# A change to a kernel

A Trainium2 kernel in Tile. Each change is traced through the code before it is run; then its result is given, and at the end why.

## The inputs

From the reference program:

~~~python
kernel_name = 'mk_hybrid_d2_jaxref_r8_632e92'
~~~

The reference program's inputs, by name, type and shape:

~~~text
L0_attn_a_X: float32 [2, 1024, 256]
L0_attn_a_Wq: float32 [256, 512]
L0_attn_a_Wk: float32 [256, 256]
L0_attn_a_Wv: float32 [256, 256]
L0_attn_a_Wo: float32 [512, 256]
L0_attn_b_Wq: float32 [256, 256]
L0_attn_b_Wk: float32 [256, 64]
L0_attn_b_Wv: float32 [256, 64]
L0_attn_b_Wproj: float32 [256, 256]
L0_ffn_W1: float32 [512, 256]
L0_ffn_b1: float32 [512]
L0_ffn_W2: float32 [512, 512]
L0_ffn_b2: float32 [512]
L0_ffn_W3: float32 [256, 512]
L0_ffn_b3: float32 [256]
L1_attn_a_Wq: float32 [256, 512]
L1_attn_a_Wk: float32 [256, 128]
L1_attn_a_Wv: float32 [256, 64]
L1_attn_a_Wo: float32 [256, 256]
L1_attn_a_lq1: float32 [16, 16]
L1_attn_a_lq2: float32 [16, 16]
L1_attn_a_lk1: float32 [16, 16]
L1_attn_a_lk2: float32 [16, 16]
L1_attn_a_rms_w: float32 [16]
L1_attn_b_Wq: float32 [256, 256]
L1_attn_b_Wk: float32 [256, 256]
L1_attn_b_Wv: float32 [256, 256]
L1_attn_b_Wo: float32 [256, 256]
L1_attn_b_Wbeta: float32 [256, 16]
L1_attn_b_ln_w: float32 [16, 16]
L1_attn_b_ln_b: float32 [16, 16]
L1_attn_b_Wg1: float32 [256, 16]
L1_attn_b_Wg2: float32 [16, 256]
L1_attn_b_norm_w: float32 [256]
L1_ffn_gate_W_packed: int32 [2048, 128]
L1_ffn_gate_scales: float32 [2048, 8]
L1_ffn_up_W_packed: int32 [2048, 128]
L1_ffn_up_scales: float32 [2048, 8]
L1_ffn_down_W_packed: int32 [256, 1024]
L1_ffn_down_scales: float32 [256, 64]
~~~

## The kernel

This version passes the check below. Parts that the changes do not touch are left out, as marked.

~~~python
import math
from contextlib import ExitStack
import numpy as np
import concourse.bass as bass
import concourse.tile as tile
from concourse import mybir
from concourse.masks import make_identity
F32 = mybir.dt.float32
I32 = mybir.dt.int32
BF16 = mybir.dt.bfloat16
AF = mybir.ActivationFunctionType
ALU = mybir.AluOpType
# ... lines 13 to 15 left out
B, T, C = 2, 1024, 256
NT = B * T
P = 128
NTT = NT // P
NB = T // P
# ... lines 21 to 30 left out
def interleave_into(out, a, b):
    interleave([lambda x=x: out.append(x) for x in a], [lambda x=x: out.append(x) for x in b])
class Net:
    def __init__(self, ctx, tc, ins):
        self.tc, self.nc, self.ins = tc, tc.nc, ins
        self._flip = 0
        self.const = ctx.enter_context(tc.tile_pool(name="const", bufs=1))
# ... lines 38 to 44 left out
    def make_constants(self):
        nc, const = self.nc, self.const
        self.ident = const.tile([P, P], F32, name="ident")
# ... lines 48 to 75 left out
    def load_w(self, pool, name, parts, engine=None):
        kc = parts[0].shape[0] // P
        n = sum(p.shape[1] for p in parts)
        w = pool.tile([P, kc, n], F32, name=name)
        at = 0
# ... lines 81 to 106 left out
    def layernorm_T(self, pool, work, psum, by_parity=False):
        nc = self.nc
        xT = pool.tile([P, 2, NT], F32, name="xnT")
        for b in range(B):
            st = work.tile([P, NB, 6], F32, tag="ln_st", name="ln_st")
            mv = work.tile([P, NB, 2], F32, tag="ln_mv", name="ln_mv")
# ... lines 113 to 118 left out
            for i in range(0, NB, 2):
                pt = psum.tile([P, 2, 2 * P], F32, tag="ln_t", name="ln_t")
                for j in range(2):
                    xn = work.tile([P, C], F32, tag="ln_xn", name="ln_xn")
# ... lines 123 to 126 left out
                    for kc in range(2):
                        src = xn[:, kc::2] if by_parity else xn[:, kc * P : (kc + 1) * P]
# ... lines 129 to 150 left out
    def layernorm_stats(self, work, tiles):
        nc = self.nc
        st = work.tile([P, B, 6], F32, tag="ln_st", name="ln_st")
        mv = work.tile([P, B, 2], F32, tag="ln_mv", name="ln_mv")
        for b, tt in enumerate(tiles):
            nc.vector.bn_stats(st[:, b, :], self.x[:, tt, :])
            nc.vector.bn_aggr(mv[:, b, :], st[:, b, :])
        mean = mv[:, :, 0]
        nc.gpsimd.tensor_scalar(mean, mean, -1.0, 1.0, ALU.mult, ALU.mult)
        return mv
    def layernorm_apply(self, work, tiles, mv, bufs=2):
        nc = self.nc
        rstd = self.rsqrt(work, mv[:, :, 1], 1.0, 1e-5, "ln")
        xn = work.tile([P, B, C], F32, tag="ln_xn", name="ln_xn", bufs=bufs)
        for b, tt in enumerate(tiles):
            nc.gpsimd.tensor_scalar(
                xn[:, b], self.x[:, tt, :], mv[:, b, 0:1], rstd[:, b : b + 1],
                ALU.add, ALU.mult,
            )
        return xn
    def layernorm_rows(self, work, tiles):
        return self.layernorm_apply(work, tiles, self.layernorm_stats(work, tiles))
    def layernorm_turn(self, work, pt, xn, by_parity, on_vector=False):
        nc = self.nc
        for b in range(B):
            for kc in range(2):
                src = xn[:, b, kc::2] if by_parity else xn[:, b, kc * P : (kc + 1) * P]
                nc.tensor.transpose(pt[:, kc, b * P : (b + 1) * P], src, self.ident)
        xT = work.tile([P, 2, B * P], F32, tag="xT", name="xT")
        if on_vector:
            nc.vector.tensor_scalar_mul(xT, pt, -1.0)
        else:
            nc.scalar.activation(xT, pt, AF.Copy, scale=-1.0)
        return xT
    def project(self, out, xT, tt, w, lo, hi):
        n = w.shape[1]
        for kc in range(n):
            self.nc.tensor.matmul(
                out, xT[:, kc, tt * P : (tt + 1) * P], w[:, kc, lo:hi],
                start=(kc == 0), stop=(kc == n - 1),
            )
    def add_projected(self, psum, work, y, i, tt, wo, bufs, bufs_t):
        nc = self.nc
        n = wo.shape[1]
        pt = psum.tile([P, 4, P], F32, tag="tp", name="yt_ps", bufs=bufs_t)
        for j in range(n):
            nc.tensor.transpose(pt[:, j, :], y[:, i, j * P : (j + 1) * P], self.ident)
        yT = work.tile([P, n, P], F32, tag="yT", name="yT")
        self.copy(yT, pt[:, 0:n, :])
        po = psum.tile([P, C], F32, tag="proj", name="po", bufs=bufs)
        for j in range(n):
            nc.tensor.matmul(po, yT[:, j, :], wo[:, j, :], start=(j == 0), stop=(j == n - 1))
        nc.vector.tensor_tensor(self.x[:, tt, :], self.x[:, tt, :], po, ALU.add)
    def rope(self, work, src, heads, d, cos, sin, halves, adds, tag, bufs=1):
# ... lines 205 to 207 left out
        s3 = src.rearrange("p (h d) -> p h d", d=d)
        nc.vector.tensor_tensor(
            t1, s3, cos.unsqueeze(1).to_broadcast([P, heads, d]), ALU.mult
        )
        for j in range(2):
            if halves:
                here = slice(j * d // 2, (j + 1) * d // 2)
                there = slice((1 - j) * d // 2, (2 - j) * d // 2)
            else:
                here, there = slice(j, d, 2), slice(1 - j, d, 2)
            nc.vector.tensor_tensor(
                t2[:, :, here], s3[:, :, there],
                sin[:, here].unsqueeze(1).to_broadcast([P, heads, d // 2]), ALU.mult,
            )
        for out, view in adds:
            nc.gpsimd.tensor_tensor(out, view(t1), view(t2), ALU.add)
# ... lines 224 to 229 stand in the diff
        for w in weights:
            at += w
            upto = round(len(pieces) * at / total)
            out.append(pieces[done:upto])
            done = upto
        return out
    def token_inputs(self, work, bank, tiles, made):
        def stats():
            made["mv"] = self.layernorm_stats(work, tiles)
        def rows():
            made["xn"] = self.layernorm_apply(work, tiles, made["mv"])
        def turn():
# ... lines 242 to 248 stand in the diff
            work = ctx.enter_context(tc.tile_pool(name="a_work", bufs=2))
            ps = ctx.enter_context(tc.tile_pool(name="a_ps", bufs=1, space=PSUM))
            ones = big.tile([P, 32], F32, name="ones")
            nc.gpsimd.memset(ones, 1.0)
            ctx.enter_context(self.in_order())
# ... lines 254 to 289 stand in the diff
        NH, NKV, HD = 16, 8, 32
# ... lines 291 to 305 stand in the diff
                            "p (s r) d -> p s r d", r=2)) for u in range(2)], "rq", 2)
        def keys(j, made):
# ... lines 308 to 330 stand in the diff
                nc.tensor.matmul(
                    po, shared["yT"][:, n, j * P : (j + 1) * P], wo[:, n, :],
                    start=(n == 0), stop=(n == 3),
                )
            xs = self.x[:, b * NB + 4 * c + j, :]
            nc.vector.tensor_tensor(xs, xs, po, ALU.add)
        def round_(u, r, kb):
            own = type("round", (), {})()
            q0 = max(512 * c, kb * P)
            m, off = 512 * (c + 1) - q0, q0 - 512 * c
            own.columns, own.last = m, kb == end
            def scores():
                pr = own.pr = work.tile([P, 4, 512], F32, tag="pr", name="pr", bufs=4)
                tiles = [
                    ps.tile([P, 2, 512], F32, tag="s", name="s", bufs=2) for _ in range(2)
                ]
# ... lines 347 to 353 stand in the diff
                for h in range(2):
                    nc.scalar.activation(
                        halves[h], tiles[h][:, :, 0:m], AF.Tanh, scale=1.0 / (16.0 * 50.0)
                    )
                for h in range(2):
                    nc.scalar.activation(halves[h], halves[h], AF.Exp, scale=50.0)
                    if kb >= 4 * c:
                        d = halves[h][:, :, 0:P]
                        nc.gpsimd.affine_select(
                            out=d, in_=d, compare_op=ALU.is_ge, fill=0.0, base=0,
                            pattern=[[0, 2], [1, P]], channel_multiplier=-1,
                        )
            def weigh():
                if kb == 0:
                    shared["py"] = ps.tile([P, 512], F32, tag="py", name="py")
                    shared["first"] = own.pr
# ... lines 370 to 376 stand in the diff
                    acc = shared["acc"] = work.tile(
                        [P, 4, 512], F32, tag="acc", name="acc", bufs=1
                    )
                    first = shared["first"]
                    nc.vector.tensor_tensor(
                        acc[:, :, off:512], first[:, :, off:512], pr[:, :, off:512], ALU.add
                    )
                    if off > 0:
                        nc.vector.tensor_copy(acc[:, :, 0:off], first[:, :, 0:off])
                elif kb > 1:
# ... lines 387 to 396 stand in the diff
                        start=True, stop=True,
                    )
                sums = work.tile([P, 16, 32], F32, tag="tns", name="turned", bufs=1)
                nc.vector.transpose(sums.rearrange("p n d -> p (n d)"), sm)
                rec = work.tile([P, 16], F32, tag="rec", name="rec")
                nc.vector.reciprocal(rec, sums[:, :, 0])
                nc.vector.tensor_tensor(
                    own.turned, own.turned, rec.unsqueeze(2).to_broadcast([P, 16, 32]), ALU.mult
                )
                nc.vector.transpose(
                    shared["yT"][:, 2 * u + r, :], own.turned.rearrange("p n d -> p (n d)")
                )
            own.scores, own.weigh, own.finish = scores, weigh, finish
            return own
        chunk = type("chunk", (), {})()
# ... lines 412 to 428 stand in the diff
        with ExitStack() as ctx:
            big = ctx.enter_context(tc.tile_pool(name="f_big", bufs=1))
            work = ctx.enter_context(tc.tile_pool(name="f_work", bufs=2))
            ps = ctx.enter_context(tc.tile_pool(name="f_ps", bufs=2, space=PSUM))
            xT = self.layernorm_T(big, work, ps)
            for c in range(4):
                cols = slice(c * 512, (c + 1) * 512)
                h1 = work.tile([P, 4, 512], F32, tag="h1", name="h1")
                h2 = work.tile([P, 4, 512], F32, tag="h2", name="h2")
                for src, at, n, w, bias, dst in (
                    (xT, cols, 2, w1, b1, h1), (h1, slice(0, 512), 4, w2, b2, h2),
                ):
                    for m in range(4):
                        ph = ps.tile([P, 512], F32, tag="ph", name="ph", bufs=3)
                        for kc in range(n):
                            nc.tensor.matmul(
                                ph, w[:, kc, m * P : (m + 1) * P], src[:, kc, at],
                                start=(kc == 0), stop=(kc == n - 1),
                            )
                        nc.scalar.activation(dst[:, m, :], ph, AF.Relu, bias=bias[:, m : m + 1])
                for j in range(4):
                    tt = 4 * c + j
                    po = ps.tile([P, C], F32, tag="po", name="po")
                    for kc in range(4):
                        nc.tensor.matmul(
                            po, h2[:, kc, j * P : (j + 1) * P], w3[:, kc, :],
                            start=(kc == 0), stop=(kc == 3),
                        )
                    xs = self.x[:, tt, :]
                    nc.vector.tensor_tensor(xs, xs, po, ALU.add)
                    nc.gpsimd.tensor_tensor(xs, xs, b3, ALU.add)
    def attn_b(self, w, wo, cos, sin):
        nc, tc = self.nc, self.tc
        lead = 10
        with ExitStack() as ctx:
            big = ctx.enter_context(tc.tile_pool(name="b_big", bufs=1))
            work = ctx.enter_context(tc.tile_pool(name="b_work", bufs=2))
            ps = ctx.enter_context(tc.tile_pool(name="b_ps", bufs=1, space=PSUM))
# ... lines 467 to 476 left out
            pools = (ps, big, work, w, wo, cos, sin, kpad, mask)
            chunks = []
            for b in range(B):
                kT = big.tile([P, T], F32, tag="kT", name="kT", bufs=2)
                v = big.tile([P, NB, 4, 32], F32, tag="v", name="v", bufs=2)
                nc.gpsimd.memset(v[:, :, :, 16:32], 1.0)
                chunks += [self.attn_b_chunk(pools, b, c, kT, v, qpad[c]) for c in range(2)]
            for step in chunks[0].inputs:
                step()
            quads, rounds, turns, fill = [], [], {}, {}
            def add(n, step):
                fill.setdefault(n, []).append(step)
            for n, chunk in enumerate(chunks):
                at = len(quads)
                size = len(chunk.quads)
                inputs = chunks[n + 1].inputs if n + 1 < len(chunks) else []
# ... lines 493 to 501 left out
            for n in range(max(fill) + 1):
                pieces = fill.get(n, [])
                here, last = (
# ... lines 505 to 519 left out
    def attn_b_chunk(self, pools, b, c, kT, v, qk):
        nc = self.nc
        ps, big, work, w, wo, cos, sin, kpad, mask = pools
        HD = 16
# ... lines 524 to 527 left out
        bank = psum
# ... lines 529 to 550 left out
        def turn_keys(j):
            i = 4 * c + j
            pt = bank("kt_ps")[:, 0:P]
            nc.tensor.transpose(pt, kpad[i % 2], self.ident)
            nc.scalar.copy(kT[:, i * P : (i + 1) * P], pt)
        def turn_queries(j):
            pt = bank("qt_ps").rearrange("p (t q) -> p t q", q=P)
            for t in range(4):
                nc.tensor.transpose(pt[:, t, :], qk[:, j, t], self.ident)
            nc.scalar.copy(shared["qT"][:, :, j * P : (j + 1) * P], pt)
        def highest(t, j, lo):
            i = 4 * c + j
            n = min(512, (i + 1) * P - lo)
            tiles = [psum("s1") for _ in range(4)]
            for g in range(4):
                rows = slice(32 * g, 32 * g + 32)
# ... lines 567 to 580 left out
        def turn(t):
            if c == 1:
                m = qk[:, :, t, :, HD]
                nc.vector.tensor_tensor(m, m, shared["nm2"][:, t], ALU.min)
            pt = bank("qm_ps").rearrange("p (j q) -> p j q", q=P)
            for j in range(4):
                nc.tensor.transpose(pt[:, j, :], qk[:, j, t], self.ident)
            qm = shared["qm"][t] = work.tile([P, 512], F32, tag="qmT", name="qmT", bufs=3)
            nc.scalar.copy(qm.rearrange("p (j q) -> p j q", q=P), pt)
        def round_(t, kb):
            own = type("round", (), {})()
            q0 = max(512 * c, kb * P)
            m, off = 512 * (c + 1) - q0, q0 - 512 * c
            def scores():
                pr = own.pr = work.tile([P, 4, 512], F32, tag="pr", name="pr", bufs=4)
                tiles = [psum("s2") for _ in range(4)]
                for g in range(4):
                    rows = slice(32 * g, 32 * g + 32)
# ... lines 599 to 610 left out
            def weigh():
                if kb == 0:
                    shared["py"] = ps.tile([P, 512], F32, tag="py", name="py")
                py = shared["py"]
                for g in range(4):
                    nc.tensor.matmul(
                        py[32 * g : 32 * g + 32, off:512], v[:, kb, g, :], own.pr[:, g, off:512],
                        start=(kb == 0), stop=(kb == end),
                    )
                if kb == end:
                    self.divide_by_sums(work, py, shared["yT"], t)
            own.scores, own.weigh = scores, weigh
            return own
        def output(j):
            po = bank("po")[:, 0:C]
            for u in range(2):
                nc.tensor.matmul(
                    po, shared["yT"][:, u, j * P : (j + 1) * P], wo[:, u, :],
                    start=(u == 0), stop=(u == 1),
                )
            xs = self.x[:, b * NB + 4 * c + j, :]
            nc.vector.tensor_tensor(xs, xs, po, ALU.add)
        chunk = type("chunk", (), {})()
        chunk.quads = [
            lambda t=t, j=j, lo=lo: highest(t, j, lo)
            for t in range(4) for j in range(4) for lo in range(0, (4 * c + j + 1) * P, 512)
        ]
        chunk.turns = [lambda t=t: turn(t) for t in range(4)]
        chunk.rounds = [round_(t, kb) for t in range(4) for kb in range(end + 1)]
        chunk.outputs = [lambda j=j: output(j) for j in range(4)]
        chunk.inputs = []
        for p in range(2):
            made = {}
# ... lines 644 to 651 left out
    def divide_by_sums(self, work, py, yT, t):
        nc = self.nc
        turned = work.tile([P, 16, 32], F32, tag="turned", name="turned")
# ... lines 655 to 659 left out
        at = 16 * (t % 2)
# ... lines 661 to 685 left out
    def attn_d_ffn1(self, w, wo, cos, sin, nlam, rms_w, deq):
        nc, tc = self.nc, self.tc
        NH, NKV, D = 16, 4, 16
        with ExitStack() as ctx:
            big = ctx.enter_context(tc.tile_pool(name="d_big", bufs=1))
            work = ctx.enter_context(tc.tile_pool(name="d_work", bufs=2))
            ps = ctx.enter_context(tc.tile_pool(name="d_ps", bufs=1, space=PSUM))
            self.ps = tc.alloc_tile_pool(name="d_ps0", bufs=1, space=PSUM)
# ... lines 694 to 711 left out
            kT = [big.tile([P, 2, T], F32, name=f"kT{b}") for b in range(B)]
# ... lines 713 to 716 left out
            at, pairs = {}, []
            def add(n, *steps):
                at.setdefault(max(n, -1), []).extend(steps)
            for i in range(NB):
# ... lines 721 to 734 left out
                stats, rows, turn, gate, gelu, up, down = self.ffn1_parts(ps, work, i, deq)
# ... lines 736 to 751 left out
            for n in range(max(at) + 1):
                if n == 16 * 4:
                    self.ps.release()
                    self.ps = tc.alloc_tile_pool(name="d_ps1", bufs=1, space=PSUM)
                    self.small = False
                fill = at.get(n, [])
                k = (len(fill) + 2) // 3, (2 * len(fill) + 2) // 3
                u, last, turned, weighed = (pair(n - j) for j in range(4))
# ... lines 760 to 780 left out
    def bank(self, ps, name):
        if self.small:
            self._flip ^= 1
            if self._flip:
                return self.ps.tile([P, 512], F32, tag="g", name=name)
        return ps.tile([P, 512], F32, tag="g", name=name)
    def attn_d_inputs(self, ps, work, tile_, i):
        def stats():
            tile_.mv = self.layernorm_stats(work, (i, NB + i))
        def rows():
            tile_.xn = self.layernorm_apply(work, (i, NB + i), tile_.mv, 1)
        def turn():
            pt = self.bank(ps, "ln_t").rearrange("p (k t) -> p k t", k=2)
            tile_.xT = self.layernorm_turn(work, pt, tile_.xn, False)
        return stats, rows, turn
    def attn_d_block(self, pools, tile_, b, qb, kT, v):
        nc = self.nc
        ps, work, w, cos, sin, half, nlam, neg_row = pools
        NH, NKV, D = 16, 4, 16
        nk = (qb + 1) * P
        here = slice(qb * P, nk)
        large = qb >= 4
        made, shared = {}, {}
        def bank(name):
            return self.bank(ps, name)
# ... lines 806 to 813 left out
        def queries():
            pq = bank("pq")
            self.project(pq, tile_.xT, b, w, 0, 512)
            qr = made["qr"] = work.tile([P, 4, NKV + 2, 32], F32, tag="qr", name="qr", bufs=1)
            roped(qr, pq, NH, lambda t: t.rearrange("p (g t) d -> p t g d", t=4))
        def keys():
            pkv = bank("pkv")
            self.project(pkv[:, 0:192], tile_.xT, b, w, 512, 704)
            kr = made["kr"] = work.tile([P, NKV + 2, 32], F32, tag="kr", name="kr", bufs=1)
            roped(kr, pkv[:, 0:128], NKV, lambda t: t)
            nc.scalar.copy(
                v[:, qb, :, 0:D], pkv[:, 128:192].rearrange("p (g d) -> p g d", d=D)
            )
        def turn_queries(a):
            if a == 0:
                made["q"] = work.tile([P, 2, 4, P], F32, tag="qT", name="qT")
            pt = bank("t_ps").rearrange("p (n q) -> p n q", q=P)
            for t in range(4):
                nc.tensor.transpose(pt[:, t, :], made["qr"][:, t, 2 * a : 2 * a + 4], self.ident)
            nc.scalar.activation(made["q"][:, a], pt, AF.Copy, scale=0.25)
        def turn_keys():
            pt = bank("t_ps").rearrange("p (n q) -> p n q", q=P)
            for a in range(2):
                nc.tensor.transpose(pt[:, a, :], made["kr"][:, 2 * a : 2 * a + 4], self.ident)
            for a in range(2):
                nc.vector.tensor_scalar_mul(kT[:, a, here], pt[:, a, :], half[:, a : a + 1])
# ... lines 840 to 922 left out
            def turn(h):
                dT = self.ps.tile(
                    [P, 512 if self.small else 1024], F32, tag="dT", name="dT"
                ).rearrange("p (n q) -> p n q", q=P)
                for kb in range(qb + 1):
                    nc.tensor.transpose(
                        dT[:, kb, :], own.p[h][0][:, kb * P : (kb + 1) * P], self.ident
                    )
                pT = work.tile([P, NB, P], F32, tag="pT", name="pT", bufs=4)
                nc.scalar.activation(pT[:, 0 : qb + 1, :], dT[:, 0 : qb + 1, :], AF.Exp)
                shared[t, s + h] = pT
# ... lines 934 to 936 left out
        def weigh(t):
            if t == 0:
                shared["py"] = ps.tile([P, 4, P], F32, tag="py", name="py")
            py = shared["py"]
            for kb in range(qb + 1):
                for g in range(4):
                    nc.tensor.matmul(
                        py[32 * g : 32 * g + 32, t, :], v[:, kb, g, :], shared[t, g][:, kb, :],
                        start=(kb == 0), stop=(kb == qb),
                    )
            if t == 3:
                if b == 0:
                    tile_.turned = work.tile(
                        [P, B, 4, 4, 32], F32, tag="turned", name="turned", bufs=1
                    )
                nc.vector.transpose(
                    tile_.turned[:, b].rearrange("p t n d -> p (t n d)"),
                    py.rearrange("p t q -> p (t q)"),
                )
# ... lines 956 to 1039 left out
        def stats():
            f.mv = self.layernorm_stats(work, (i, NB + i))
        def rows():
            f.xn = self.layernorm_apply(work, (i, NB + i), f.mv, 1)
        def turn():
            pt = self.bank(ps, "ln_t").rearrange("p (k t) -> p k t", k=2)
            f.xT = self.layernorm_turn(work, pt, f.xn, True)
            f.inter = work.tile([P, 16, B * P], F32, tag="inter", name="inter", bufs=1)
        def hidden(m2, w):
            ph = self.bank(ps, "ph").rearrange("p (j t) -> p j t", j=2)
            for j in range(2):
                m = 2 * m2 + j
                for kc in range(2):
                    nc.tensor.matmul(
                        ph[:, j, :], w[:, kc, m * P : (m + 1) * P], f.xT[:, kc, :],
                        start=(kc == 0), stop=(kc == 1),
                    )
            out = f.inter[:, 2 * m2 : 2 * m2 + 2, :]
            if w is wg:
                nc.scalar.copy(out, ph)
            else:
                nc.vector.tensor_tensor(out, out, ph, ALU.mult)
# ... lines 1062 to 1080 left out
    def ttt_ffn1(self, w, deq):
        nc, tc = self.nc, self.tc
        D = 16
        with ExitStack() as ctx:
            big = ctx.enter_context(tc.tile_pool(name="t_big", bufs=1))
            work = ctx.enter_context(tc.tile_pool(name="t_work", bufs=2))
            ps = ctx.enter_context(tc.tile_pool(name="t_ps", bufs=1, space=PSUM))
# ... lines 1088 to 1113 left out
            t.w2 = big.tile([P, 4, D], F32, name="w2")
# ... lines 1115 to 1140 left out
            for i in range(NB):
# ... lines 1142 to 1180 left out
                outputs = self.ttt_outputs(i, data, qh)
                last_ffn, ffn = ffn, self.ffn1_tile(i, deq)
# ... lines 1183 to 1185 left out
    def ttt_product(self, out, lhs, rhs, first, start_all=False):
# ... lines 1187 to 1193 left out
    def ttt_inputs(self, i):
        nc, t = self.nc, self.t
        big, work, ps, dram = t.pools
        w = t.w
        D = 16
# ... lines 1199 to 1203 left out
        def turn():
            pt = gen("ln_t").rearrange("p (k t) -> p k t", k=2)
            t_.xT = self.layernorm_turn(work, pt, t_.xn, False)
# ... lines 1207 to 1222 left out
        def keys():
# ... lines 1224 to 1297 left out
        def weights(pairs):
            ag, kq = t_.ag, t_.kq
            for pair in pairs:
# ... lines 1301 to 1308 left out
                at = slice(2 * pair, 2 * pair + 2)
# ... lines 1310 to 1342 left out
            own = work.tile([P, 2, B, 8, 16], F32, tag="own", name="own", bufs=1)
# ... lines 1344 to 1364 left out
    def ttt_step(self, n, data, last):
        nc, t = self.nc, self.t
        work, ps = t.pools[1:3]
        D = 16
        def tile_(name, shape=(P, 4, D), bufs=2):
# ... lines 1370 to 1379 left out
        sq, sm = tile_("k_sq"), tile_("var", (P, 4))
# ... lines 1381 to 1399 left out
    def ttt_outputs(self, i, data, qh):
        nc, t = self.nc, self.t
        big, work, ps, dram = t.pools
        D = 16
# ... lines 1404 to 1406 left out
        def normalize():
# ... lines 1408 to 1411 left out
            src = qh_d.rearrange("(h c) n b e -> n b c h e", c=16)
# ... lines 1413 to 1418 left out
            for step in range(2):
# ... lines 1420 to 1426 left out
                if step == 0:
# ... lines 1428 to 1432 left out
        def turn():
            pt = ps.tile([P, 2, B * P], F32, tag="gen", name="o_t", bufs=2)
            for b in range(B):
                for kc in range(2):
                    nc.tensor.transpose(
                        pt[:, kc, b * P : (b + 1) * P], o[:, b, kc * P : (kc + 1) * P], self.ident
                    )
            data.oT = work.tile([P, 2, B * P], F32, tag="xT", name="oT")
            nc.scalar.copy(data.oT, pt)
        def project():
            po = ps.tile([P, B, C], F32, tag="gen", name="po", bufs=2)
            for b in range(B):
                self.project(po[:, b], data.oT, b, t.w["wo"], 0, C)
                xs = self.x[:, b * NB + i, :]
                nc.vector.tensor_tensor(xs, xs, po[:, b], ALU.add)
        return [normalize, turn, project]
    def ffn1_tile(self, i, deq):
        nc, t = self.nc, self.t
        big, work, ps, dram = t.pools
        wg, wu, wd = deq
        f = type("ffn", (), {})()
        inter = []
        def rows():
            f.xn = self.layernorm_rows(work, (i, NB + i))
        def turn():
            pt = ps.tile([P, 2, B * P], F32, tag="gen", name="ln_t", bufs=2)
            f.xT = self.layernorm_turn(work, pt, f.xn, True)
        def hidden(m2):
            pg, pu = (ps.tile([P, 2, 256], F32, tag="g", name=n, bufs=2) for n in ("pg", "pu"))
            for ph, m_ in ((pg, wg), (pu, wu)):
                for j in range(2):
                    m = 2 * m2 + j
                    for kc in range(2):
                        nc.tensor.matmul(
                            ph[:, j, :], m_[:, kc, m * P : (m + 1) * P], f.xT[:, kc, :],
                            start=(kc == 0), stop=(kc == 1),
                        )
            out = work.tile([P, 2, 256], F32, tag="inter", name="inter", bufs=9)
            nc.scalar.activation(out, pg, AF.Gelu_apprx_tanh)
            nc.vector.tensor_tensor(out, out, pu, ALU.mult)
            inter.append(out)
        def down(b, half):
            if b == half == 0:
                f.po = ps.tile([P, B, C], F32, tag="po", name="po")
            for m in range(8 * half, 8 * half + 8):
                nc.tensor.matmul(
                    f.po[:, b], inter[m // 2][:, m % 2, b * P : (b + 1) * P],
                    wd[:, m % 2, (m // 2) * C : (m // 2 + 1) * C],
                    start=(m == 0), stop=(m == 15),
                )
            if half == 1:
                xs = self.x[:, b * NB + i, :]
                nc.vector.tensor_tensor(xs, xs, f.po[:, b], ALU.add)
# ... lines 1486 to 1493 stand in the diff
        net.load_x(ins["L0_attn_a_X"])
        net.make_constants()
        nlam = net.diff_lambda(ins)
        todo = STAGES[first:last]
        wd_ = tc.alloc_tile_pool(name="wd", bufs=1)
        p = "L1_attn_a_"
        wd = net.load_w(wd_, "wd", [ins[p + k] for k in ("Wq", "Wk", "Wv")])
        wdo = net.load_w(wd_, "wdo", [ins[p + "Wo_ugtd"]])
        rms_w = wd_.tile([P, 1], F32, name="rms_w")
        nc.scalar.dma_start(rms_w, ins[p + "rms_w"])
        rope_d = net.load_rope(wd_, "rope_d", 32)
        with tc.tile_pool(name="w0", bufs=1) as w0:
            rope_a = net.load_rope(w0, "rope_a", 32)
            rope_b = net.load_rope(w0, "rope_b", 16)
            p = "L0_attn_a_"
            wa = net.load_w(w0, "wa", [ins[p + k] for k in ("Wq", "Wk", "Wv")])
            wao = net.load_w(w0, "wao", [ins["L0_attn_a_Wo_urs"]])
            p = "L0_ffn_"
            w1, w2, w3 = (net.load_w(w0, f"w{i}", [ins[f"{p}W{i}T"]]) for i in (1, 2, 3))
            b1, b2 = (w0.tile([P, 4], F32, name=f"b{i}") for i in (1, 2))
            for i, t in ((1, b1), (2, b2)):
                nc.scalar.dma_start(t, ins[f"{p}b{i}"])
            b3 = net.load_row(w0, "b3", ins[p + "b3"])
            p = "L0_attn_b_"
            wb = net.load_w(w0, "wb", [ins[p + k] for k in ("Wq", "Wk", "Wv")])
# ... lines 1519 to 1525 stand in the diff
                    net.attn_b(wb, wbo, *rope_b)
            if {"attn_d", "ttt"} & set(todo):
                w4 = ctx.enter_context(tc.tile_pool(name="w4", bufs=1, side="right"))
                deq = [
                    net.dequantize(w4, k, ins[f"L1_ffn_{k}_packed"], ins[f"L1_ffn_{k}_scales"])
                    for k in ("gate", "up", "down")
                ]
        if "attn_d" in todo:
            net.attn_d_ffn1(wd, wdo, *rope_d, nlam, rms_w, deq)
        wd_.release()
        if "ttt" in todo:
            w1_ = ctx.enter_context(tc.tile_pool(name="w1", bufs=1))
            p = "L1_attn_b_"
            tw = {
                "wqkv": net.load_w(w1_, "wt", [ins[p + k] for k in ("Wq", "Wk", "Wv")]),
                "wo": net.load_w(w1_, "wto", [ins[p + "Wo"]]),
                "wbeta": net.load_w(w1_, "wbeta", [ins[p + "Wbeta"]]),
                "wg1": net.load_w(w1_, "wg1", [ins[p + "Wg1"]]),
                "ln_w": net.load_row(w1_, "ln_w", ins[p + "ln_w"]),
                "ln_b": net.load_row(w1_, "ln_b", ins[p + "ln_b"]),
            }
            for k, shape in (
                ("Wg2", [16, C]), ("norm_w", [P, 2]), ("ln_w_hc", [P, 2, 16])
            ):
                tw[k.lower()] = w1_.tile(shape, F32, name=k.lower())
                nc.scalar.dma_start(tw[k.lower()], ins[p + k])
            net.ttt_ffn1(tw, deq)
        o = out.rearrange("b (i p) c -> p (b i) c", p=P)
        for j in range(4):
            nc.sync.dma_start(o[:, 4 * j : 4 * j + 4, :], net.x[:, 4 * j : 4 * j + 4, :])
def _rope_tables(d, halves):
    f = np.float32
    inv = f(1.0) / np.power(f(10000.0), np.arange(0, d, 2, dtype=f) / f(d))
    ang = (np.arange(T, dtype=f)[:, None] * inv[None, :]).astype(np.float64)
    cos, sin = np.cos(ang), np.sin(ang)
    if halves:
        c, s = np.concatenate([cos, cos], 1), np.concatenate([-sin, sin], 1)
    else:
        c, s = np.stack([cos, cos], 2).reshape(T, d), np.stack([-sin, sin], 2).reshape(T, d)
    both = np.stack([c, s]).astype(f).reshape(2, NB, P, d)
    return np.ascontiguousarray(both.transpose(2, 0, 1, 3))
def arrange(inputs):
    a = {k: np.asarray(v) for k, v in inputs.items()}
# ... lines 1569 to 1575 left out
    for i in (1, 2, 3):
        out[f"L0_ffn_W{i}T"] = a[f"L0_ffn_W{i}"].T
    for i in (1, 2):
        out[f"L0_ffn_b{i}"] = a[f"L0_ffn_b{i}"].reshape(4, P).T
# ... lines 1580 to 1583 left out
    for k in ("Wq", "Wk", "Wv", "Wg2", "Wo", "ln_w", "ln_b", "norm_w"):
# ... lines 1585 to 1587 left out
        else:
            lead = () if k in ("ln_w", "ln_b", "norm_w") else t.shape[:1]
            t = t.reshape(*lead, 2, 8, 16).swapaxes(-3, -2).reshape(*lead, C)
        out[f"L1_attn_b_{k}"] = t
    out["L1_attn_b_norm_w"] = out["L1_attn_b_norm_w"].reshape(2, P).T
    for k in ("gate", "up"):
        for part in ("W_packed", "scales"):
            t = a[f"L1_ffn_{k}_{part}"].T
            t = t.reshape(-1, 8, P, 2).transpose(0, 1, 3, 2).reshape(-1, 2048)
            out[f"L1_ffn_{k}_{part.replace('W_', '')}"] = t
    t = a["L1_ffn_down_W_packed"].T.reshape(8, P, C).transpose(1, 0, 2)
    out["L1_ffn_down_packed"] = t.reshape(P, 2048)
    t = a["L1_ffn_down_scales"].T.reshape(8, 8, C).transpose(1, 0, 2)
    out["L1_ffn_down_scales"] = t.reshape(8, 2048)
    out["rope_a"] = _rope_tables(32, True)
# ... lines 1603 to 1609 stand in the diff
        k: nc.dram_tensor(f"in_{k}", v.shape, mybir.dt.from_np(v.dtype), kind="ExternalInput").ap()
        for k, v in arrays.items()
    }
    out = nc.dram_tensor("out", (B, T, C), F32, kind="ExternalOutput").ap()
    with tile.TileContext(nc) as tc:
        build(tc, ins, out, first, last)
    return nc
def kernel(**inputs):
    from concourse.bass_utils import run_bass_kernel_spmd
    arrays = arrange(inputs)
    nc = program(arrays)
    r = run_bass_kernel_spmd(nc, [{f"in_{k}": v for k, v in arrays.items()}], core_ids=[0])
    return r.results[0]["out"]
~~~

## The check

Each version is built for the chip and then run in the instruction-level simulator with its race detector on. The run must end, and the outputs must be finite and agree with the reference within bounds. A version can fail by a data race, a semaphore race, a deadlock, NaN or inf, wrong values, a read of memory that it has not written, or a refusal by the build. The simulator fills memory that was never written with NaN and refuses most reads of bytes that still belong to an earlier tile. Tile gives a tile its slot at its first write; tiles of one tag take their slots in the order in which the code first writes them, while other ready work may be reordered; a deadlock over slots is found when the kernel is built. The race detector takes semaphore waits and drains, with what follows from them, as order. Queue order serves between TensorE's matmuls and transposes, except in the row-tile case below; on another engine it does not order a compute instruction's write after an earlier compute instruction's read, whatever the distance. It also counts as data races, when nothing orders them, two engines on one PSUM bank and 32-partition quadrant, reads included; two matmuls from different row tiles of one tiling mode into one bank and quadrant; and two Pool instructions in which different Q7 cores both read or both write the same 16 partitions, the cores being counted from each operand's start partition. A wait on an engine's compute instruction covers its earlier compute instructions. Most reads of SBUF or PSUM bytes last written under another tensor's name are refused, padding included.

## Change 1, to the kernel above

~~~diff
--- before.py
+++ after.py
@@ -224,6 +224,21 @@
     def in_order(self):
         ET = mybir.EngineType
         return self.tc.manual_schedule(engines={ET.PE, ET.DVE, ET.Activation, ET.Pool})
+    def share(self, weights, pieces):
+        total, cost = sum(weights), sum(c for c, _ in pieces)
+        out, at, done, spent = [], 0.0, 0, 0.0
+        for n, w in enumerate(weights):
+            at += w
+            here = []
+            while done < len(pieces) and (
+                n == len(weights) - 1
+                or spent + pieces[done][0] / 2 <= cost * at / total
+            ):
+                spent += pieces[done][0]
+                here.append(pieces[done][1])
+                done += 1
+            out.append(here)
+        return out
     def spread(self, weights, pieces):
         total, at, out = sum(weights), 0.0, []
         done = 0
@@ -242,7 +257,7 @@
             pt = bank("ln_t").rearrange("p (k t) -> p k t", k=2)
             made["xT"] = self.layernorm_turn(work, pt, made["xn"], False, True)
         return [stats, rows, turn]
-    def attn_a(self, w, wo, cos, sin):
+    def attn_a_ffn0(self, w, wo, cos, sin, ffn):
         nc, tc = self.nc, self.tc
         with ExitStack() as ctx:
             big = ctx.enter_context(tc.tile_pool(name="a_big", bufs=1))
@@ -254,36 +269,106 @@
             pools = (ps, big, work, w, wo, cos, sin, ones)
             chunks = []
             for b in range(B):
-                kT = big.tile([P, 2, T], F32, tag="kT", name="kT", bufs=2)
-                v = big.tile([P, NB, 8, 32], F32, tag="v", name="v", bufs=2)
+                kT, v = {}, {}
                 chunks += [self.attn_a_chunk(pools, b, c, kT, v) for c in range(2)]
-            for step in chunks[0].inputs:
+            def bank(name):
+                return ps.tile([P, 512], F32, tag="g", name=name, bufs=3)
+            after = [self.ffn0_pieces(work, bank, 4 * n, *ffn) for n in range(4)]
+            for _, step in chunks[0].inputs:
                 step()
+            def mixed(a, b):
+                out = []
+                interleave_into(out, a, b)
+                return out
+            none = [(1.0, lambda: None)] * 3
+            held = 9
+            beside = [
+                chunks[1].inputs,
+                mixed(chunks[2].inputs, none + chunks[0].outputs + after[0]),
+                mixed(chunks[3].inputs, none + chunks[1].outputs),
+                none + mixed(chunks[2].outputs + after[2][:6], after[1]) + after[2][6:-held],
+            ]
             rounds, fill = [], []
-            for n, chunk in enumerate(chunks):
-                inputs = chunks[n + 1].inputs if n + 1 < len(chunks) else []
-                outs = chunks[n - 1].outputs if n else []
-                pieces = []
-                interleave_into(pieces, inputs, [lambda: None] * 2 + outs if outs else [])
-                fill += self.spread([r.columns for r in chunk.rounds], pieces)
+            for chunk, pieces in zip(chunks, beside):
+                fill += self.share([r.columns + 100 for r in chunk.rounds], pieces)
                 rounds += chunk.rounds
-            for n in range(len(rounds) + 2):
-                here, last, ended = (
-                    rounds[n - j] if 0 <= n - j < len(rounds) else None for j in range(3)
+            for n in range(len(rounds) + 3):
+                here, turned, ended = (
+                    rounds[n - j] if 0 <= n - j < len(rounds) else None for j in (0, 2, 3)
                 )
                 pieces = fill[n] if n < len(fill) else []
                 if here:
                     here.scores()
                 for piece in pieces[:1]:
                     piece()
-                if last:
-                    last.weigh()
+                if turned:
+                    turned.weigh()
                 if ended and ended.last:
                     ended.finish()
                 for piece in pieces[1:]:
                     piece()
-            for step in chunks[-1].outputs:
+            rest = mixed(after[2][-held:], chunks[3].outputs + after[3][:6]) + after[3][6:]
+            for _, step in rest:
                 step()
+    def ffn0_pieces(self, work, bank, i, w1, w2, w3, b1, b2, b3):
+        nc = self.nc
+        f = type("ffn", (), {})()
+        def stats(p):
+            f.mv = self.layernorm_stats(work, (i + 2 * p, i + 2 * p + 1))
+        def rows(p):
+            tiles = (i + 2 * p, i + 2 * p + 1)
+            f.xn = self.layernorm_apply(work, tiles, f.mv)
+            for tt in tiles:
+                xs = self.x[:, tt, :]
+                nc.gpsimd.tensor_tensor(xs, xs, b3, ALU.add)
+        def turn(p):
+            if p == 0:
+                f.xT = work.tile([P, 2, 512], F32, tag="fx", name="fxT", bufs=1)
+            pt = bank("ln_t").rearrange("p (k t) -> p k t", k=2)
+            for j in range(2):
+                for kc in range(2):
+                    nc.tensor.transpose(
+                        pt[:, kc, j * P : (j + 1) * P], f.xn[:, j, kc * P : (kc + 1) * P],
+                        self.ident,
+                    )
+            nc.vector.tensor_scalar_mul(f.xT[:, :, 2 * p * P : 2 * (p + 1) * P], pt, -1.0)
+        def hidden(m, part, src, w, bias, dst):
+            n = w.shape[1]
+            if part == 0:
+                f.ph = bank("ph")
+                if m == 0:
+                    h = work.tile([P, 4, 512], F32, tag=dst, name=dst, bufs=1)
+                    setattr(f, dst, h)
+            for kc in range(2 * part, 2 * part + 2):
+                nc.tensor.matmul(
+                    f.ph, w[:, kc, m * P : (m + 1) * P], getattr(f, src)[:, kc],
+                    start=(kc == 0), stop=(kc == n - 1),
+                )
+            if 2 * part + 2 == n:
+                nc.vector.tensor_scalar(
+                    getattr(f, dst)[:, m, :], f.ph, bias[:, m : m + 1], 0.0, ALU.add, ALU.max
+                )
+        def output(j):
+            po = bank("po")[:, 0:C]
+            for kc in range(4):
+                nc.tensor.matmul(
+                    po, f.h2[:, kc, j * P : (j + 1) * P], w3[:, kc, :],
+                    start=(kc == 0), stop=(kc == 3),
+                )
+            xs = self.x[:, i + j, :]
+            nc.vector.tensor_tensor(xs, xs, po, ALU.add)
+        out = []
+        for p in range(2):
+            out += [(0.8, lambda p=p, s=s: s(p)) for s in (stats, rows, turn)]
+        for m in range(4):
+            out.append((1.75, lambda m=m: hidden(m, 0, "xT", w1, b1, "h1")))
+        for m in range(4):
+            for part in range(2):
+                out.append(
+                    (1.75, lambda m=m, part=part: hidden(m, part, "h1", w2, b2, "h2"))
+                )
+        out += [(1.75, lambda j=j: output(j)) for j in range(4)]
+        return out
     def attn_a_chunk(self, pools, b, c, kT, v):
         nc = self.nc
         ps, big, work, w, wo, cos, sin, ones = pools
@@ -291,15 +376,17 @@
         shared, roped = {}, {}
         end = 4 * c + 3
         def bank(name):
-            return ps.tile([P, 512], F32, tag="g", name=name, bufs=2)
+            return ps.tile([P, 512], F32, tag="g", name=name, bufs=3)
         def queries(j, made):
             if j == 0:
                 shared["qT"] = big.tile([P, 2, 2, 512], F32, tag="qT", name="qT", bufs=2)
+                kT[c] = big.tile([P, 2, 512], F32, tag="kT", name="kT", bufs=3)
+                v[c] = big.tile([P, 4, 8, 32], F32, tag="v", name="v", bufs=3)
                 shared["yT"] = big.tile([P, 4, 512], F32, tag="yT", name="yT", bufs=2)
             i = 4 * c + j
             pq = bank("pq")
             self.project(pq, made["xT"], j % 2, w, 0, 512)
-            qr = roped["q"] = work.tile([P, 2, 2, 4, HD], F32, tag="qr", name="qr")
+            qr = roped["q", j] = work.tile([P, 2, 2, 4, HD], F32, tag="qr", name="qr")
             self.rope(work, pq, NH, HD, cos[:, i, :], sin[:, i, :], True,
                       [(qr[:, u].rearrange("p r s d -> p s r d"),
                         lambda t, u=u: t[:, 8 * u : 8 * u + 8, :].rearrange(
@@ -308,23 +395,22 @@
             i = 4 * c + j
             pkv = bank("pkv")
             self.project(pkv, made["xT"], j % 2, w, 512, 1024)
-            kr = roped["k"] = work.tile([P, NKV, HD], F32, tag="kr", name="kr")
+            kr = roped["k", j] = work.tile([P, NKV, HD], F32, tag="kr", name="kr")
             self.rope(work, pkv[:, 0:256], NKV, HD, cos[:, i, :], sin[:, i, :], True,
                       [(kr, lambda t: t)], "rq", 2)
-            nc.vector.tensor_copy(v[:, i], pkv[:, 256:512].rearrange("p (h d) -> p h d", d=HD))
+            nc.vector.tensor_copy(v[c][:, j], pkv[:, 256:512].rearrange("p (h d) -> p h d", d=HD))
         def turn_queries(j):
             pt = bank("t_ps").rearrange("p (n q) -> p n q", q=P)
             for n in range(4):
-                nc.tensor.transpose(pt[:, n, :], roped["q"][:, n // 2, n % 2], self.ident)
+                nc.tensor.transpose(pt[:, n, :], roped["q", j][:, n // 2, n % 2], self.ident)
             nc.vector.tensor_copy(
                 shared["qT"].rearrange("p u r t -> p (u r) t")[:, :, j * P : (j + 1) * P], pt
             )
         def turn_keys(j):
-            i = 4 * c + j
             pt = bank("t_ps").rearrange("p (n q) -> p n q", q=P)
             for u in range(2):
-                nc.tensor.transpose(pt[:, u, :], roped["k"][:, 4 * u : 4 * u + 4, :], self.ident)
-            nc.vector.tensor_copy(kT[:, :, i * P : (i + 1) * P], pt[:, 0:2])
+                nc.tensor.transpose(pt[:, u, :], roped["k", j][:, 4 * u : 4 * u + 4, :], self.ident)
+            nc.vector.tensor_copy(kT[c][:, :, j * P : (j + 1) * P], pt[:, 0:2])
         def output(j):
             po = bank("po")[:, 0:C]
             for n in range(4):
@@ -347,7 +433,7 @@
                 for s in range(4):
                     rows = slice(32 * s, 32 * s + 32)
                     nc.tensor.matmul(
-                        tiles[s // 2][:, s % 2, 0:m], kT[rows, u, kb * P : (kb + 1) * P],
+                        tiles[s // 2][:, s % 2, 0:m], kT[kb // 4][rows, u, kb % 4 * P : (kb % 4 + 1) * P],
                         shared["qT"][rows, u, r, off:512], start=True, stop=True,
                     )
                 halves = [pr[:, 2 * h : 2 * h + 2, off:512] for h in range(2)]
@@ -370,7 +456,7 @@
                 py, pr = shared["py"], own.pr
                 for s in range(4):
                     nc.tensor.matmul(
-                        py[32 * s : 32 * s + 32, off:512], v[:, kb, 4 * u + s, :],
+                        py[32 * s : 32 * s + 32, off:512], v[kb // 4][:, kb % 4, 4 * u + s, :],
                         pr[:, s, off:512], start=(kb == 0), stop=(kb == end),
                     )
                 if kb == 1:
@@ -387,10 +473,10 @@
                     acc = shared["acc"][:, :, off:512]
                     nc.vector.tensor_tensor(acc, acc, pr[:, :, off:512], ALU.add)
                 if kb == end:
-                    own.turned = work.tile([P, 16, 32], F32, tag="tny", name="turned")
+                    own.turned = work.tile([P, 16, 32], F32, tag="tny", name="turned", bufs=1)
                     nc.vector.transpose(own.turned.rearrange("p n d -> p (n d)"), py)
             def finish():
-                sm = ps.tile([P, 512], F32, tag="sm", name="sm")
+                sm = bank("sm")
                 for s in range(4):
                     nc.tensor.matmul(
                         sm[32 * s : 32 * s + 32, :], ones, shared["acc"][:, s, :],
@@ -412,17 +498,21 @@
         chunk.rounds = [
             round_(u, r, kb) for u in range(2) for r in range(2) for kb in range(end + 1)
         ]
-        chunk.outputs = [lambda j=j: output(j) for j in range(4)]
+        chunk.outputs = [(1.75, lambda j=j: output(j)) for j in range(4)]
         chunk.inputs = []
         for p in range(2):
             made = {}
             i = b * NB + 4 * c + 2 * p
-            chunk.inputs += self.token_inputs(work, bank, (i, i + 1), made)
-            for j in (2 * p, 2 * p + 1):
-                chunk.inputs += [
-                    lambda j=j, m=made: queries(j, m), lambda j=j, m=made: keys(j, m),
-                    lambda j=j: turn_queries(j), lambda j=j: turn_keys(j),
-                ]
+            chunk.inputs += [
+                (0.8, step) for step in self.token_inputs(work, bank, (i, i + 1), made)
+            ]
+            j = 2 * p
+            for cost, f, *args in (
+                (1.75, queries, j, made), (1.75, keys, j, made), (1.75, queries, j + 1, made),
+                (0.6, turn_queries, j), (1.75, keys, j + 1, made), (0.35, turn_keys, j),
+                (0.6, turn_queries, j + 1), (0.35, turn_keys, j + 1),
+            ):
+                chunk.inputs.append((cost, lambda f=f, args=args: f(*args)))
         return chunk
     def ffn0(self, w1, w2, w3, b1, b2, b3):
         nc, tc = self.nc, self.tc
@@ -1486,8 +1576,8 @@
         return [rows, turn] + [lambda m=m: hidden(m) for m in range(8)] + [
             lambda b=b, h=h: down(b, h) for b in range(B) for h in range(2)
         ]
-STAGES = ["attn_a", "ffn0", "attn_b", "ffn0", "attn_d", "ttt"]
-def build(tc, ins, out, first=0, last=6):
+STAGES = ["attn_a", "attn_b", "ffn0", "attn_d", "ttt"]
+def build(tc, ins, out, first=0, last=5):
     nc = tc.nc
     with ExitStack() as ctx:
         net = Net(ctx, tc, ins)
@@ -1519,7 +1609,7 @@
             wbo = net.load_w(w0, "wbo", [ins["L0_attn_b_Wproj_ugtd"]])
             for s in todo:
                 if s == "attn_a":
-                    net.attn_a(wa, wao, *rope_a)
+                    net.attn_a_ffn0(wa, wao, *rope_a, (w1, w2, w3, b1, b2, b3))
                 elif s == "ffn0":
                     net.ffn0(w1, w2, w3, b1, b2, b3)
                 elif s == "attn_b":
@@ -1603,7 +1693,7 @@
     out["rope_b"] = _rope_tables(16, True)
     out["rope_d"] = _rope_tables(32, False)
     return {k: np.ascontiguousarray(v) for k, v in out.items()}
-def program(arrays, first=0, last=6):
+def program(arrays, first=0, last=5):
     import concourse.bacc as bacc
     nc = bacc.Bacc("TRN2", target_bir_lowering=False, num_devices=1)
     ins = {
~~~

### Trace

1. Hunks in order.
- `share`: new splitter of (cost, step) pairs over rounds.
- `attn_a_ffn0`: kT and v become dicts; `bank` is tag "g" with 3 slots; `beside` mixes pieces; weigh lags 2 rounds and finish lags 3.
- `ffn0_pieces`: tags "fx", "h1", "h2" (bufs=1), PSUM from "g", writes `self.x`.
- `attn_a_chunk`: kT/v tiles per chunk with bufs=3, indexed `kb // 4`, `kb % 4`; `roped` keyed by j; "tny" bufs=1; `sm` moves to tag "g"; inputs and outputs carry costs.
- STAGES loses one ffn0; `last` becomes 5; call site renamed.

2. PSUM space. "s" is 2 tiles of `[P, 2, 512]` F32, two banks each, so 4. "g" takes 3 and "py" 1. The sum is 8 banks of 2 KiB, exactly the partition. It fits. SBUF: fx adds 4 KiB, h1 and h2 8 KiB each; kT and v go from 32 to 24 KiB; "tny" gives back 2 KiB. Growth is about 10 KiB; the total cannot be formed from the printed lines.

3. Does `pr` (bufs=4) survive a lag of 2? Round n's pr is written at iteration n and weighed at n+2. The kb=0 pr is kept as `shared["first"]` and read at the kb=1 weigh, iteration n0+3. The tile that reuses its slot is written at n0+4. This closes.

4. `acc` (bufs=1): the next group's acc is first written at kb=1's weigh, iteration e+4 with e the previous last round. The previous finish is at e+3. `py`: DVE transposes it at e+2, and the next group's first matmul is issued at e+3. `tny` is used at e+2 and e+3, and the next one comes at least four rounds later. All three close.

5. kT and v slots. Chunk 3's kT and v take the slots of chunk 0, whose last readers are rounds of chunk 1 with kb ≤ 3 (`kT[kb // 4]`). v's first new write is in `keys(0, ...)`, with `queries` before it, during chunk 2's rounds. By then those rounds have been issued. Chunk 0's dict and chunk 1's are shared per batch, so `kT[0]` exists when c=1 reads it. No cycle appears.

6. `fx` (bufs=1) in the mix of after[1] and after[2]. after[2]'s `turn(0)` is item 6 of a 10-item list merged with 22 items; after[1]'s last read of fx is item 9 of the 22. An even merge puts about 13 of the 22 before item 6. This closes if the merge is even; `interleave` itself is left out. after[2]'s hidden pieces come after the whole mix, so h1 and h2 close too.

7. Operands. `nc.vector.tensor_scalar(..., f.ph, bias[:, m : m + 1], 0.0, ALU.add, ALU.max)` has one PSUM input, one [P,1] scalar and an SBUF output, all fp32; VectorE may read PSUM. The Pool adds of b3 touch SBUF only. In `rows`, layernorm_apply reads x before b3 is added, and residual plus b3 plus output is right.

8. When may a chunk's `output` run? It reads `shared["yT"][:, n, ...]` for n = 0..3. `yT[:, 3]` is written by `finish` of the last round, u=1, r=1 (`2 * u + r` = 3). With N the next chunk's first round, that round is N-1, and `rounds[n - 3]` makes finish run at iteration N+2. In the loop the order is scores, `pieces[:1]`, weigh, finish, `pieces[1:]`. So an output must not be placed before iteration N+2, nor be that iteration's first piece.

9. Chunk 0's outputs, beside chunk 1. Costs: 22 inputs cost 22.6; none 3, outputs 7, after[0] 6×0.8 + 16×1.75 = 32.8. The total is 65.4. Weights for c=1 per group: 5×612 + 484 + 356 + 228 = 4128, so 16512 in all. Allowances are 2.42 at N, 4.85 at N+1, 7.27 at N+2. An even merge of 22 and 29 puts three none and three inputs before output 0. The third input has 4.6 + 0.4 = 5.0 > 4.85, so it is piece 0 of N+2; output 0 has 5.4 + 0.875 = 6.275 and is piece 1, after finish. This closes, narrowly.

10. Chunk 1's outputs, beside chunk 2: 32.6 over 6720. Allowances are 2.97, 5.32, 7.04. About nine inputs and three none precede output 0, costing over 11. It falls past N+3. This closes.

11. Chunk 2's outputs, beside chunk 3: `none + mixed(chunks[2].outputs + after[2][:6], after[1]) + after[2][6:-held]`. Here the three none are not mixed with inputs. Total: 3 + 7 + 4.8 + 32.8 + 7×1.75 = 59.85. Allowances: 59.85×612/16512 = 2.218 at N, 4.437 at N+1, 6.655 at N+2. The tests for none are 0.5 and 1.5 (N), then 2.5 (N+1); spent is 3.0.

12. Next comes the merge of 10 with 22. `interleave` is left out, so each even order is tried.
- Output 0 first: 3.875 ≤ 4.437, so it runs at N+1.
- One stats piece first: 3.4 passes, spent 3.8; output 0 gives 4.675 > 4.437, so it is piece 0 of N+2.
- Two pieces of after[1] first: 3.4 and 4.2 pass, spent 4.6; output 0 gives 5.475, again piece 0 of N+2.

All three run before finish. Only three or more of after[1] ahead of output 0 would save it, and a ratio of 2.2 does not give that in an even merge.

13. What does it read then? The fourth matmul takes `yT[:, 3, 0:128]` of chunk 2's tile, which nothing has written yet. yT has bufs=2, so chunk 2's tile sits in chunk 0's slot, and those bytes were last written under chunk 0's yT. Tile orders accesses as coded, so no wait supplies the missing write; the later finish merely waits for the read. There is no cycle, so the build does not stop here. PE and DVE keep code order under `in_order`.

14. Weighing. Slots, banks and operands closed. The finding is output 0 of chunk 2 placed ahead of the finish that fills `yT[:, 3]`; it holds for each even merge tried and depends only on the unseen `interleave`. The forecast is a refused read of another tile's bytes at that matmul, before any comparison of values.

Verdict before the run: it reads memory that it has not written, or goes out of bounds (chance of passing: 17 in 100).

### Result

The version read memory that it had not written, or went out of bounds.

~~~text
RuntimeError: Attempt to read data for sbuf tensor yT_992 (id: 177) accessed memory that's potentially conflicting with
  - yT_205 (line 385, 
~~~

## Trying a fix

Steps 11 to 13 found this. yT_992 is likely chunk 2's tile and yT_205, with line 385 (its `tile()` line), likely chunk 0's, whose slot returns under bufs=2. Output 0 reads `yT[:, 3]` before the last `finish`. The message is cut after that line.

~~~diff
--- before.py
+++ after.py
@@ -287,5 +287,5 @@
                 mixed(chunks[2].inputs, none + chunks[0].outputs + after[0]),
                 mixed(chunks[3].inputs, none + chunks[1].outputs),
-                none + mixed(chunks[2].outputs + after[2][:6], after[1]) + after[2][6:-held],
+                none * 2 + mixed(chunks[2].outputs + after[2][:6], after[1]) + after[2][6:-held],
             ]
             rounds, fill = [], []
~~~

Six empty pieces make the total 62.85 and the allowances 2.33, 4.66 and 6.99. Two run at N and three at N+1; the sixth is piece 0 of N+2, so output 0 comes after `finish` in every merge order. Space and the order of the real pieces stay. The N+2 margin is a piece position, not a wait. Chunk 0's outputs, equally close, likely passed already. A hidden fault in the later pieces or an uneven `interleave` remains possible. Chance of passing: 84 in 100.

The patched version passed the check.

The pass bears out the forecast for chunk 3's list: output 0 now follows `finish`. The patch cures the fault by placing output 0 after `finish` in program order, so that Tile can make the read wait for the write; it was not run on a chip. It gives up a little filling: three more empty places stand beside chunk 3. The order still depends on the costs. `none + chunks[0].outputs + after[0]` keeps three empties beside chunk 1 and deserves the same guard.

## Why change 1 failed

A piece that reads a tile must be issued after the step that writes the plane it reads. Tile orders accesses as they are coded, so it cannot supply a write that comes later in the code. Here the pipeline's lag, the costs and weights in `share`, the empty pieces and the merge set that order.

The kernel before the change ran `finish` in N+1, and beside chunk 3 its `spread` put two empties and four outputs evenly over the 32 rounds.

A chip would give wrong values (not run): by the code, the fourth matmul would multiply a stale plane. The refusal is the checker's stated rule.

The trace in hindsight. Steps 8, 11, 12 and 13 decided it, and their numbers hold on a recount. Steps 6, 9, 10 and 12 rested on `interleave`, which is left out. Step 9 needs three inputs ahead of output 0; with two, 4.6 + 0.875 = 5.475 exceeds 4.848 and output 0 would come before `finish` there too. The patched version leaves that list alone and passed, which speaks for three inputs there. The message prints neither the reading instruction nor the merge order. For chunk 3 the patched version no longer needs that order: its sixth empty piece takes the first place of N+2 whatever the merge.

To carry over. When a software pipeline's lag grows and its fill pieces are placed by cost, compute the iteration and position of the first piece that reads a result against the iteration of the step that finishes it, for each chunk's list separately.
